# A change to a kernel

A Trainium2 kernel in raw Bass. Each change is traced through the code before it is run; then its result is given, and at the end why.

## The inputs

From the reference program:

~~~python
kernel_name = 'mk_gnn_resnorm_d4_gnn_r8_47b7a5'
~~~

The reference program's inputs, by name, type and shape:

~~~text
x: float32 [12500, 64]
src: int32 [412500]
dst: int32 [412500]
edge_attr_32: float32 [412500, 32]
edge_type_64: int32 [412500]
edge_weight1: float32 [412500, 1]
L0_gnn_basis: float32 [64, 64, 64]
L0_gnn_comp: float32 [64, 64]
L0_gnn_bias: float32 [64]
L0_gnn_res_w: float32 [64, 64]
L0_gnn_res_b: float32 [64]
L0_gnn_gamma: float32 [64]
L0_gnn_beta: float32 [64]
L1_gnn_W1: float32 [64, 128]
L1_gnn_b1: float32 [128]
L1_gnn_W2: float32 [128, 64]
L1_gnn_b2: float32 [64]
L2_gnn_mW1: float32 [160, 128]
L2_gnn_mb1: float32 [128]
L2_gnn_mW2: float32 [128, 64]
L2_gnn_mb2: float32 [64]
L2_gnn_uW1: float32 [128, 128]
L2_gnn_ub1: float32 [128]
L2_gnn_uW2: float32 [128, 64]
L2_gnn_ub2: float32 [64]
~~~

## The kernel

This version passes the check below. Parts that the changes do not touch are left out, as marked.

~~~python
import numpy as np
import concourse.bass as bass
from concourse import mybir
from contextlib import ExitStack
F32 = mybir.dt.float32
I32 = mybir.dt.int32
BF16 = mybir.dt.bfloat16
ALU = mybir.AluOpType
ACT = mybir.ActivationFunctionType
AX = mybir.AxisListType
N = 12500
E = 412500
P = 128
NT = 98
# ... lines 15 to 17 left out
KB = 26
EB = K * P
NB = 135
# ... lines 21 to 28 left out
KA = 30
NA = -(-E // (P * KA))
LA = -(-E // P) - (NA - 1) * KA
# ... lines 32 to 34 left out
W = 5
NH2 = NT // 2
HD = NH2 * P
GC = 5
GN = KA // GC
TR = KA // 3
TH = TR // 2
RS = GC * ((W + 1) * NT + P)
# ... lines 43 to 46 left out
def build(nc, x, xT, meta, metaA, dstp, d0, half, dstr, wgt, efT, base, basa, ident, iota, basis, compT, l0v, res_wT,
          W1, l1b1, W2, l1b2, mW1, mb1, mW2, mb2, uW1, ub1, uW2, ub2, out):
    ctx = ExitStack()
    with ctx:
# ... lines 51 to 61 left out
        idt = sb("idt", [P, P])
        io = sb("io", [P, P])
# ... lines 64 to 66 left out
        X = sb("X", [P, NT * 64])
# ... lines 68 to 71 left out
        halfi = sb("halfi", [1, 2 * NB + 4], I32)
# ... lines 73 to 80 left out
        big = sb("big", [P, 4 * KB * P])
        G = [big[:, j * KB * P:(j + 1) * KB * P] for j in range(2)]
        OH = [big[:, (j + 2) * KB * P:(j + 3) * KB * P] for j in range(2)]
# ... lines 84 to 86 left out
        PT_ = ctx.enter_context(nc.psum_tensor("ps", [P, 4096], F32))
        PS = [PT_[:, 512 * i:512 * (i + 1)] for i in range(8)]
        x3 = X[:, :].rearrange("p (t f) -> p t f", f=64)
        z65 = Z[:, :].rearrange("p (t f) -> p t f", f=65)
        z3 = z65[:, :, 0:64]
        B3 = [big[:, NT * 64 * q:NT * 64 * (q + 1)].rearrange("p (t f) -> p t f", f=64) for q in range(2)]
        def bc_f(v, t=NT, f=64):
            return v.unsqueeze(2).to_broadcast([P, t, f])
        def bc_t(v, t, f):
            return v.unsqueeze(1).to_broadcast([P, t, f])
# ... lines 97 to 109 left out
        used = []
        GENERAL = ["sa", "sb", "st", "sv", "su", "sn", "sz", "sl", "sq", "sr", "sx", "sw", "sk"]
        def edge_phase(names, body, *swdge):
            own = {n: ctx.enter_context(nc.semaphore(f"p{len(used)}_{n}")) for n in ("sg", "sh", "sc") + swdge}
            used.append(own)
# ... lines 115 to 138 left out
        def at(b, n):
            return type(b) is int and b == n
        def reg(e, v):
            return v if type(v) is int else e.snap(v)
# ... lines 143 to 152 left out
        def ytab(sm, block, s):
            def loc(name, shape, dt=F32):
                return s.enter_context(nc.sbuf_tensor(name, shape, dt))
            xt = [loc(f"xt{q}", [P, 4 * P]) for q in range(2)]
            xr = loc("xr", [P, 4 * P])
            xh = loc("xh", [P, 4 * P], BF16)
            xA = [loc(f"xA{q}", [P, 4 * P], BF16) for q in range(2)]
            xB = [loc(f"xB{q}", [P, 4 * P], BF16) for q in range(2)]
            R = [loc(f"R{q}", [P, 4096], BF16) for q in range(3)]
            st = [OH[0], G[0], OH[1], G[1]]
            Wt = [big[:, 8192 + c * 512:8704 + c * 512].rearrange("p (r o) -> p r o", o=8) for c in range(8)]
# ... lines 164 to 168 left out
            bas = big[0:64, 0:8192].rearrange("b (o i) -> b o i", i=P)
            cT = wA[0:64, 0:64]
            first_of = acc[:, 3 * NCA + 1:3 * NCA + 1 + NA]
            H = 2048
            LO, HI = slice(0, 64), slice(64, P)
            def wps(c):
                return PS[c][:, :].rearrange("p (o r) -> p r o", r=64)
            def store(e, t):
                for h in range(2):
                    u = 2 * t + h
                    e.wait_ge(sm["cv"], 2 * (u + 1))
                    e.wait_ge(sm["ca"], 2 * (u + 1))
                    e.dma_start(Yd[t * P:(t + 1) * P, h * H:(h + 1) * H], st[u % 4][:, 0:H]).then_inc(sm[f"y{u % 4}"], 16)
            @block.sync
            def _(e):
                def load(g):
                    t0, n = GRP[g]
                    if g >= 2:
                        e.wait_ge(sm["sp"], 7 * (g - 1))
                    for h in (LO, HI):
                        e.dma_start(xt[g % 2][h, 0:n * P], xT[:, t0 * P:(t0 + n) * P]).then_inc(sm[f"x{g % 2}"], 16)
                for q in range(4):
                    e.dma_start(big[0:64, 2048 * q:2048 * (q + 1)], basis[:, 2048 * q:2048 * (q + 1)]).then_inc(sm[f"wq{q}"], 16)
                load(0)
# ... lines 193 to 199 stand in the diff
                e.sem_inc(sm["go"], 1)
                e.dma_start(di, dstp).then_inc(sm["d"], 16)
                e.dma_start(d0i, d0.to_broadcast([P, NCA + 1])).then_inc(sm["d"], 16)
                for t in range(NT):
                    if t % 4 == 2 and t // 4 + 2 < len(GRP):
                        load(t // 4 + 2)
                    store(e, t)
                for u in range(4):
                    e.wait_ge(sm[f"y{u}"], 16 * len(range(u, 2 * NT, 4)))
            @block.gpsimd
            def _(e):
                link = chain(e, sm["sp"])
                flags = chain(e, sm["fl"])
                outside = (lambda: nc.gpsimd.tensor_copy(da, di),
                           lambda: nc.gpsimd.tensor_copy(df, d0i),
                           lambda: nc.gpsimd.tensor_tensor(lo_, da, df[:, 0:NCA], ALU.subtract),
                           lambda: nc.gpsimd.tensor_tensor(hi_, df[:, 1:NCA + 1], da, ALU.subtract),
                           lambda: nc.gpsimd.tensor_tensor(da, df[:, 1:NCA + 1], df[:, 0:NCA], ALU.subtract),
                           lambda: nc.gpsimd.tensor_scalar(da, da, (W + 1) / 2, None, ALU.subtract),
                           lambda: nc.gpsimd.tensor_tensor(da, da, da, ALU.mult),
                           lambda: nc.gpsimd.tensor_scalar(da, da, (W / 2) ** 2, None, ALU.is_gt),
# ... lines 221 to 225 left out
                           lambda: nc.gpsimd.tensor_tensor(lo_.rearrange("p (b k) -> p b k", k=KA),
                                                           df[:, 0:NCA].rearrange("p (b k) -> p b k", k=KA),
                                                           bc_f(first_of, NA, KA), ALU.subtract),
                           lambda: nc.gpsimd.tensor_scalar(lo_, lo_, P - W + 0.5, None, ALU.is_gt),
# ... lines 230 to 287 left out
            def _(e):
# ... lines 289 to 302 left out
                nc.vector.tensor_reduce(cnt, da, AX.X, ALU.add).then_inc(sm["fc"], 1)
# ... lines 304 to 307 left out
            def _(e):
                e.dma_start(cT, compT).then_inc(sm["wc"], 16)
                loads = [(vec(i), l0v[i:i + 1, :].to_broadcast([P, 64])) for i in range(4)]
                loads += [(vec(V_B1, 128), l1b1.to_broadcast([P, 128])), (vec(V_B2), l1b2.to_broadcast([P, 64])),
                          (vec(V_MB1, 128), mb1.to_broadcast([P, 128])), (vec(V_MB2), mb2.to_broadcast([P, 64])),
                          (vec(V_UB2), ub2.to_broadcast([P, 64]))]
                for d, sr in loads:
                    e.dma_start(d, sr).then_inc(sm["v"], 16)
                for c in range(10):
                    if c < 8:
                        e.wait_ge(sm["we"], c + 1)
                        nc.scalar.activation(R3[0][:, :, 8 * c:8 * c + 8], wps(c), ACT.Copy).then_inc(sm["w0"], 1)
                    if 1 <= c < 9:
                        e.wait_ge(sm["w1"], c)
                        nc.scalar.activation(R3[1][:, :, 8 * c - 8:8 * c], Wt[c - 1], ACT.Copy).then_inc(sm["w2"], 1)
                    if c >= 2:
                        e.wait_ge(sm["w3"], c - 1)
                        nc.scalar.activation(R3[2][LO, :, 8 * c - 16:8 * c - 8], Wt[c - 2][LO], ACT.Copy).then_inc(sm["ws"], 1)
                evac(e, 1, "ca", lambda d, sr: nc.scalar.activation(d, sr, ACT.Copy), range(NT))
                e.wait_ge(sm["v"], 16 * len(loads))
        phase(["wq0", "wq1", "wq2", "wq3", "wc", "we", "l", "go", "v", "w0", "w1", "w2", "w3", "ws", "x0", "x1", "sp", "d", "fl", "fc", "fm", "m", "cv", "ca", "y0", "y1", "y2", "y3"], ytab)
        def typed_pass(sm, block, s):
            table = Yd.rearrange("n (r o) -> (n r) o", o=64)
            def loc(name, shape, dt=F32):
                return s.enter_context(nc.sbuf_tensor(name, shape, dt))
            gv = [v.rearrange("p (k f) -> p k f", f=65) for v in (big[:, 0:KA * 65], loc("gv1", [P, KA * 65])[:, :])]
            o0, o1 = KA * 65, KA * 65 + KA * P
            oh = big[:, o0:o1].rearrange("p (k n) -> p k n", n=P)
# ... lines 336 to 345 stand in the diff
            chunks = [slice(GC * g, GC * (g + 1)) for g in range(GN)]
            ag = [PS[0][0:65, P * j:P * (j + 1)] for j in range(2)]
            pw = [PS[0][:, 2 * P + KA * j:2 * P + KA * (j + 1)] for j in range(2)]
            iof = PS[1][:, 0:W * NT]
            bank = [PS[2 + q][:, 0:W * NT].rearrange("p (d h c) -> p h d c", h=2, c=NH2) for q in range(6)]
            wgt_ = [mt[j][:, MA - KA:MA].bitcast(F32) for j in range(2)]
            def two(v):
                return v.rearrange("p (s k) -> p s k", k=KA)
            def sync(e):
                def load(b, j):
                    e.dma_start(mt[j][:, :], metaA[b]).then_inc(sm[f"m{j}"], 16)
                def store(b, j, i):
                    node = e.value_load(basea[0:1, bass.ds(b, 1)], min_val=0, max_val=N)
                    e.wait_ge(sm["cc"], KA * b + LA if at(b, NA - 1) else reg(e, KA * b + KA))
                    e.wait_ge(sm[f"o{1 - j}"], 32 * (i + j) + 32)
                    for h in range(2):
                        e.dma_start(Ah[h][:, bass.ds(node, P), :].rearrange("p n c -> p (n c)"),
                                    aj[j][:, HD * h:HD * (h + 1)]).then_inc(sm[f"o{j}"], 16)
                def turn(b, j, i):
                    if type(b) is not int or b + 2 < NA:
                        b = reg(e, b)
                        e.wait_ge(sm["pw"], reg(e, b + 1))
                        e.wait_ge(sm["pl"], reg(e, b + 1))
# ... lines 369 to 376 left out
            def gpsimd(e):
                def turn(b, j, i):
                    if not at(b, 0):
                        e.wait_ge(sm["pe"], reg(e, b))
                    e.wait_ge(sm["ix"], reg(e, b + 1))
                    e.sem_inc(sm["pool"], 1)
                    first, last = at(b, 0), at(b, NA - 1)
                    fourth, half = reg(e, TH * b - 1), reg(e, b)
                    for k in range(LA if last else KA):
                        if k == 15 and not first:
                            e.wait_ge(sm["cm0"], fourth)
                            e.sem_inc(sm["pool"], 1)
                        if k == 25 and not first:
                            e.wait_ge(sm["hs"], half)
                            e.sem_inc(sm["pool"], 1)
                        e.indirect_dma_start(
                            gv[j][:, k, 0:64], None, table,
                            bass.IndirectOffsetOnAxis(ap=ix[j][:, k:k + 1], axis=0)).then_inc(sm[f"g{j}"], 16)
                short_pairs(e, turn, NA)
            def vector(e):
                for h in range(4):
# ... lines 398 to 405 stand in the diff
                    e.wait_ge(sm[f"m{j}"], loaded)
                    nc.vector.scalar_tensor_tensor(out=ix[j][:, :], in0=mt[j][:, 0:KA], scalar=float(NR),
                                                   in1=mt[j][:, KA:2 * KA], op0=ALU.mult, op1=ALU.add).then_inc(sm["ix"], 1)
                    nc.vector.tensor_scalar(cl[j][:, 0:KA], mt[j][:, 0:KA], 7, None, ALU.logical_shift_right)
                    nc.vector.tensor_scalar(cl[j][:, KA:2 * KA], mt[j][:, 0:KA], P - 1, None, ALU.bitwise_and)
                    nc.vector.tensor_tensor(vw[j][:, 0:KA], mt[j][:, 2 * KA:3 * KA], mt[j][:, 3 * KA:4 * KA], ALU.subtract)
                    nc.vector.tensor_tensor(vw[j][:, KA:2 * KA], mt[j][:, 3 * KA + 1:4 * KA + 1], mt[j][:, 2 * KA:3 * KA],
                                            ALU.subtract)
                    nc.vector.tensor_tensor(rl[j][:, :], mt[j][:, 2 * KA:3 * KA], mt[j][:, 3 * KA:3 * KA + 1].to_broadcast([P, KA]),
                                            ALU.subtract).then_inc(sm["pr"], 1)
                    e.wait_ge(sm["pr"], n)
                    nc.vector.scalar_tensor_tensor(out=two(vw[j][:, :]), in0=two(vw[j][:, :]), scalar=float(NT),
# ... lines 418 to 429 stand in the diff
                    dst = acc[0:65, bass.ds(at, P)]
                    nc.vector.tensor_tensor(dst, dst, ag[j], ALU.add).then_inc(sm["acc"], 1)
                def weight(j):
                    nc.vector.tensor_copy(pw[j], wgt_[j]).then_inc(sm["pw"], 1)
                def places(j):
                    nc.vector.tensor_tensor(pl[j], mt[j][0:1, 3 * KA:4 * KA], mt[j][0:1, 3 * KA:3 * KA + 1].to_broadcast([1, KA]),
                                            ALU.subtract).then_inc(sm["pl"], 1)
# ... lines 437 to 476 stand in the diff
                short_pairs(e, turn, NA)
                e.wait_ge(sm["pe"], NA + 1)
                add(NA - 1, 1)
            def tensor(e):
                e.sem_inc(sm["pe"], 1)
                def turn(b, j, i):
                    first, last, b = at(b, 0), at(b, NA - 1), reg(e, b)
# ... lines 484 to 498 stand in the diff
                    kn = LA if last else KA
                    for k in range(kn):
                        mm = nc.tensor.matmul(ag[j], gv[j][:, k, :], oh[:, k, :], start=(k == 0), stop=(k == kn - 1))
                        if k == HS - 1:
                            mm.then_inc(sm["hs"], 1)
                    mm.then_inc(sm["pe"], 1)
                short_pairs(e, turn, NA)
            def scalar(e):
                e.sem_inc(sm["o0"], 32)
                e.sem_inc(sm["o1"], 32)
                def turn(b, j, i):
                    kn, first, second, b = LA if at(b, NA - 1) else KA, at(b, 0), at(b, 1), reg(e, b)
                    ready, copied = [reg(e, TH * b + h + 1) for h in range(TH)], KA * b
                    if second:
                        e.wait_ge(sm["zj"], 1)
                    e.wait_ge(sm[f"o{j}"], 32 * i + 32)
                    e.sem_inc(sm["ro"], 1)
                    e.wait_ge(sm["pl"], reg(e, b + 1))
                    e.sem_inc(sm["rp"], 1)
                    for k in range(kn):
                        t = k // 3
                        if k % 6 == 0:
                            v = nc.values_load_multi_w_load_instructions(
                                pl[j][0:1, k:k + 6], engines=[mybir.EngineType.Activation], min_val=0, max_val=P - W,
# ... lines 523 to 525 left out
                        if k or not first:
                            e.wait_ge(sm["cc"], copied + k)
                        nc.scalar.activation(aw[j][:, :, bass.ds(v[k % 6], W), :], bank[3 * (t % 2) + k % 3], ACT.Copy).then_inc(sm["cc"], 1)
# ... lines 529 to 531 left out
        def conv(table, tag, stores):
            def body(sm, block, s):
                wz = big[:, 0:NT * 96].bitcast(BF16).rearrange("p (t f) -> p t f", f=192)
                b0 = NT * 96 + HD // 2
                buf = [big[:, NT * 96:b0].bitcast(BF16),
                       s.enter_context(nc.sbuf_tensor(f"cb{tag}0", [P, HD], BF16))[:, :],
                       s.enter_context(nc.sbuf_tensor(f"cb{tag}1", [P, HD], BF16))[:, :],
                       Z[:, 0:HD // 2].bitcast(BF16)]
                rest = [s.enter_context(nc.sbuf_tensor(f"cr{tag}{j}", [P, PT * 64], F32))[:, :].rearrange("p (t f) -> p t f", f=64)
                        for j in range(2)]
                col = [v[:, 0:HD].rearrange("p (n c) -> p n c", c=NH2) for v in buf]
# ... lines 543 to 545 left out
                def load(e, h, b, j, i):
                    u = 2 * j + h
                    e.wait_ge(sm["fr"], 2 * b + (h + 1))
                    e.dma_start(buf[u][:, 0:HD], Ah[h][:, bass.ds(b * P, P), :].rearrange("p n c -> p (n c)")).then_inc(sm[f"w{u}"], 16)
# ... lines 550 to 563 left out
                def vector(e):
# ... lines 565 to 581 left out
                    def turn(b, j, i):
# ... lines 583 to 586 left out
                        nc.vector.tensor_reduce(tt[j], pa[j].rearrange("p (s f) -> p f s", s=3), AX.X,
# ... lines 588 to 590 left out
                def tensor(e):
                    e.sem_inc(sm["tr"], 2)
                    e.sem_inc(sm["fr"], 4)
                    def place(b, j):
# ... lines 595 to 597 left out
                        nc.tensor.transpose(pt[j], tt[j], idt[:, :]).then_inc(sm["tr"], 1)
# ... lines 599 to 629 left out
        def general(sm, table, typed, wide, stores=0):
# ... lines 631 to 639 left out
            def chunks(e, f):
# ... lines 641 to 646 left out
            def sync(e):
# ... lines 648 to 660 left out
                chunks(e, f)
# ... lines 662 to 667 left out
            def gpsimd(e):
# ... lines 669 to 686 left out
                chunks(e, f)
            def tensor(e):
                def f(b, k, c):
# ... lines 690 to 693 left out
                    nc.tensor.transpose(PS[0][:, 0:P], dB, idt[:, :]).then_inc(sm["st"], 1)
# ... lines 695 to 702 left out
                chunks(e, f)
                def g(t):
                    e.wait_ge(sm["sl"], t * 16 + 16)
                    nc.tensor.transpose(PS[3][:, 0:P], back, idt[:, :]).then_inc(sm["st"], 1)
                tiles(e, g)
            def vector(e):
# ... lines 709 to 713 left out
                ready(nc.vector.tensor_scalar(LT, io[:, :], pcol[:, :], None, ALU.is_lt))
                e.sem_inc(sm["sx"], 1)
                def f(b, k, c):
# ... lines 717 to 729 left out
                    nc.vector.tensor_copy(dB, dF.to_broadcast([P, P])).then_inc(sm["sb"], 1)
                    e.wait_ge(sm["st"], c + 1)
                    link(nc.vector.tensor_scalar(S, PS[0][:, 0:P], dF, None, ALU.is_equal))
                    link(nc.vector.tensor_tensor(tmp, S, LT, ALU.mult))
                    link(nc.vector.tensor_reduce(cN, tmp, AX.X, ALU.add))
# ... lines 735 to 750 left out
                chunks(e, f)
# ... lines 752 to 760 left out
        def ln_vector(e, link, sm, src, d, sq, pre=None):
            def step(p):
                if p < NPC:
# ... lines 764 to 766 left out
                    link(nc.vector.tensor_reduce(st1[:, c], src[:, c, :], AX.X, ALU.add))
                    nc.vector.scalar_tensor_tensor(out=d[:, c, :], in0=bc_f(st1[:, c], PT), scalar=-1.0 / 64,
                                                   in1=src[:, c, :], op0=ALU.mult, op1=ALU.add).then_inc(sm["ld"], 1)
                if p:
                    e.wait_ge(sm["lq"], p)
                    link(nc.vector.tensor_reduce(st2[:, PC[p - 1]], sq[:, PC[p - 1], :], AX.X, ALU.add))
                if p == NPC:
                    nc.vector.tensor_scalar(st2[:, :], st2[:, :], 1.0 / 64, EPS, ALU.mult, ALU.add).then_inc(sm["v"], 1)
            return step
        def ln_scalar(e, sm, d, sq, p):
            e.wait_ge(sm["ld"], p + 1)
            nc.scalar.activation(sq[:, PC[p], :], d[:, PC[p], :], ACT.Square).then_inc(sm["lq"], 1)
        def roots(e, sm, n, v):
            e.wait_ge(sm["v"], n)
            nc.scalar.activation(v, v, ACT.Sqrt).then_inc(sm["r"], 1)
        def dense0(sm, block, s):
            xt = OH[0][:, 0:1536].rearrange("p (a n) -> p a n", a=3)
            tr = OH[0][0:64, 1536:3072].rearrange("p (a n) -> p a n", a=3)
            junk = big[0:64, 0:2 * PT * P].rearrange("p (a n) -> p a n", a=2)
            cv = OH[1][0:64, 2600:2616]
            bias, resb, gam, bet, neg, mean, var, scl, sft = (cv[:, i:i + 1] for i in range(9))
            sums, sqs = OH[1][0:64, 2620:2645], OH[1][0:64, 2650:2657]
            dg1, dr = OH[1][:, 2800:2898], OH[1][:, 2900:2998]
            d3, sq3 = B3[1], B3[0]
            NG = len(GRP)
            def real(g):
                t0, n = GRP[g]
                return slice(t0 * P, min((t0 + n) * P, N))
            def at(p):
                return -(-PT * (p + 1) // 4) - 1
# ... lines 797 to 802 stand in the diff
                    if g >= 3:
                        e.wait_ge(sm["pe"], g - 2)
                    e.dma_start(xt[0:64, g % 3, 0:n * P], xT[:, t0 * P:(t0 + n) * P]).then_inc(sm[f"x{g % 3}"], 16)
                write_table(e, sm, Td)
            @block.tensor
            def _(e):
                e.wait_ge(sm["w"], 16)
                e.wait_ge(sm["one"], 3)
                for g, (t0, n) in enumerate(GRP):
                    e.wait_ge(sm[f"x{g % 3}"], 16 * (g // 3 + 1))
                    if g >= 3:
                        e.wait_ge(sm["rl"], g - 2)
                    nc.tensor.matmul(PS[g % 3][:, 0:n * P], wA[:, 0:128], xt[:, g % 3, 0:n * P],
                                     start=True, stop=True).then_inc(sm["pe"], 1)
                for g, (t0, n) in enumerate(GRP):
                    e.wait_ge(sm["sc"], g + 1)
                    if g >= 3:
                        e.wait_ge(sm["zx"], g - 2)
                    for t in range(n):
                        last = nc.tensor.transpose(PS[3 + g % 3][:, t * P:(t + 1) * P],
                                                   acc[:, (t0 + t) * P:(t0 + t + 1) * P], idt[:, :])
                    last.then_inc(sm["at2"], 1)
                to_acc(e, sm, 65)
            @block.vector
            def _(e):
                link = chain(e, sm["d"])
                for v in (xt[64:128, :, :], wA[64:128, 0:128], wA[0:64, 64:128]):
                    nc.vector.memset(v, 0.0).then_inc(sm["one"], 1)
                e.wait_ge(sm["cv"], 64)
                link(nc.vector.tensor_scalar(neg, bias, -1.0, None, ALU.mult))
                for g, (t0, n) in enumerate(GRP):
                    c = real(g)
                    e.wait_ge(sm["rl"], g + 1)
                    nc.vector.scalar_tensor_tensor(out=acc[0:64, c], in0=acc[0:64, c], scalar=neg,
                                                   in1=tr[:, g % 3, 0:c.stop - c.start], op0=ALU.max, op1=ALU.add,
                                                   accum_out=sums[:, g:g + 1]).then_inc(sm["y"], 1)
                e.wait_ge(sm["y"], NG)
                link(nc.vector.tensor_reduce(mean, sums, AX.X, ALU.add))
                nc.vector.tensor_scalar(mean, mean, -1.0 / N, None, ALU.mult).then_inc(sm["bd"], 1)
                e.wait_ge(sm["bq"], NPC)
                link(nc.vector.tensor_reduce(var, sqs, AX.X, ALU.add))
                nc.vector.tensor_scalar(var, var, 1.0 / N, EPS, ALU.mult, ALU.add).then_inc(sm["v"], 1)
                e.wait_ge(sm["r"], 1)
                e.wait_ge(sm["bd"], 1)
                link(nc.vector.reciprocal(var, var))
                link(nc.vector.tensor_tensor(scl, var, gam, ALU.mult))
# ... lines 849 to 854 stand in the diff
                    nc.vector.tensor_copy(deg[:, t0:t0 + n].unsqueeze(2), a[:, :, 64:65])
                    nc.vector.tensor_tensor(z3[:, t0:t0 + n, :], a[:, :, 0:64], x3[:, t0:t0 + n, :],
                                            ALU.add).then_inc(sm["zx"], 1)
                    for p in range(NPC):
                        if g == at(p):
                            e.wait_ge(sm["zx"], g + 1)
                            step(p)
                step(NPC)
                nc.vector.tensor_scalar(dg1, deg[:, :], 1.0, 1.0, ALU.add, ALU.max).then_inc(sm["dg"], 1)
                e.wait_ge(sm["dg"], 2)
                nc.vector.tensor_copy(z65[:, :, 64:65], dg1.unsqueeze(2))
                link(nc.vector.reciprocal(dinv[:, :], dg1))
                e.wait_ge(sm["r"], 2)
                link(nc.vector.reciprocal(st2[:, :], st2[:, :]))
                link(nc.vector.tensor_tensor(dr, st2[:, :], dinv[:, :], ALU.mult))
                for p in range(NPC):
                    nc.vector.tensor_tensor(z3[:, PC[p], :], d3[:, PC[p], :], bc_f(dr[:, PC[p]], PT),
                                            ALU.mult).then_inc(sm["tv"], 1)
                for p in range(NPC):
                    nc.vector.tensor_tensor(x3[:, PC[p], :], d3[:, PC[p], :], bc_f(st2[:, PC[p]], PT), ALU.mult)
                nc.vector.memset(acc[0:64, NP:ACCW], 0.0)
            @block.scalar
            def _(e):
# ... lines 878 to 895 left out
                for g, (t0, n) in enumerate(GRP):
                    c = slice(t0 * P, (t0 + n) * P)
                    nc.scalar.activation(acc[0:64, c], acc[0:64, c], ACT.Identity, bias=sft, scale=scl).then_inc(sm["sc"], 1)
                    for p in range(NPC):
                        if g == min(at(p) + 3, NG - 1):
                            ln_scalar(e, sm, d3, sq3, p)
                e.wait_ge(sm["dg"], 1)
                nc.scalar.activation(dg1, dg1, ACT.Sqrt).then_inc(sm["dg"], 1)
                roots(e, sm, 2, st2[:, :])
                acc_copies(e, sm, 65)
        def table_wait(e, sm, t_end):
            e.wait_ge(sm["tv"], (t_end + PT - 1) // PT)
# ... lines 908 to 912 left out
        def to_acc(e, sm, F):
            for g, (t0, n) in enumerate(GRP):
                table_wait(e, sm, t0 + n)
                if g >= 2:
                    e.wait_ge(sm["ac"], g - 1)
                for t in range(n):
                    last = nc.tensor.transpose(PS[6 + g % 2][0:F, t * P:(t + 1) * P], z65[:, t0 + t, 0:F], idt[:, :])
                last.then_inc(sm["at"], 1)
        def acc_copies(e, sm, F):
            for g, (t0, n) in enumerate(GRP):
                e.wait_ge(sm["at"], g + 1)
                nc.scalar.activation(acc[0:F, t0 * P:(t0 + n) * P], PS[6 + g % 2][0:F, 0:n * P],
                                     ACT.Copy).then_inc(sm["ac"], 1)
        def dense1(sm, block, s):
# ... lines 927 to 947 left out
            def _(e):
                e.wait_ge(sm["w"], 48)
                def first(g):
# ... lines 951 to 964 left out
                def third(g):
# ... lines 966 to 969 left out
                    for t in range(n):
                        last = nc.tensor.transpose(PS[4 + g % 2][0:64, t * P:(t + 1) * P], z3[:, t0 + t, :], idt[:, :])
                    last.then_inc(sm["t"], 1)
                for g in range(NG + 2):
                    for d, f in enumerate((first, second, third)):
# ... lines 975 to 977 left out
            def _(e):
# ... lines 979 to 981 left out
                for g, (t0, n) in enumerate(GRP):
                    e.wait_ge(sm["q"], g + 1)
                    r = PS[2 + g % 2][:, 0:n * 64].rearrange("p (t f) -> p t f", f=64)
                    nc.vector.tensor_tensor(z3[:, t0:t0 + n, :], r, bc_f(d2[:, t0:t0 + n], n, 64),
# ... lines 986 to 999 left out
        def dense1b(sm, block, s):
            xT2 = [wB[:, :], wC[:, :]]
            pq = [G[0][:, 1024 * q:1024 * q + 1024].rearrange("p (t f) -> p t f", f=256) for q in range(3)]
            sq3 = big[:, 3200:3200 + NT * 64].rearrange("p (t f) -> p t f", f=64)
# ... lines 1004 to 1021 left out
            def _(e):
                for g, (t0, n) in enumerate(GRP):
                    if g >= 2:
                        e.wait_ge(sm["ev"], g - 1)
                    for t in range(n):
                        last = nc.tensor.transpose(PS[g % 2][:, t * P:(t + 1) * P], acc[:, (t0 + t) * P:(t0 + t + 1) * P],
                                                   idt[:, :])
                    last.then_inc(sm["pe"], 1)
                e.wait_ge(sm["w"], 32)
                def tr(g):
# ... lines 1032 to 1035 left out
                    for t in range(n):
                        last = nc.tensor.transpose(PS[g % 2][0:64, t * P:(t + 1) * P], x3[:, t0 + t, :], idt[:, :])
# ... lines 1038 to 1054 left out
            def _(e):
# ... lines 1056 to 1058 left out
                for g, (t0, n) in enumerate(GRP):
                    e.wait_ge(sm["pe"], g + 1)
                    a = PS[g % 2][:, 0:n * P].rearrange("p (t f) -> p t f", f=P)[:, :, 0:64]
                    nc.vector.tensor_tensor(z3[:, t0:t0 + n, :], a, bc_f(dinv[:, t0:t0 + n], n, 64),
                                            ALU.mult).then_inc(sm["ev"], 1)
                e.wait_ge(sm["ev"], NG)
                e.wait_ge(sm["xb"], 1)
# ... lines 1066 to 1072 left out
                for p in range(NPC):
                    nc.vector.tensor_tensor(x3[:, PC[p], :], z3[:, PC[p], :], bc_f(st2[:, PC[p]], PT),
                                            ALU.mult).then_inc(sm["tv"], 1)
                for g, (t0, n) in enumerate(GRP):
# ... lines 1077 to 1080 left out
                    nc.vector.tensor_tensor(pq[g % 3][:, 0:n, 128:256], b,
                                            bc_t(vec(V_MB1, 128), n, P), ALU.add).then_inc(sm["eq"], 1)
            @block.gpsimd
            def _(e):
                nc.gpsimd.tensor_tensor(x3, x3, bc_t(vec(V_B2), NT, 64), ALU.add).then_inc(sm["xb"], 1)
# ... lines 1086 to 1107 left out
        def wide(sm, block, s):
# ... lines 1109 to 1124 left out
            def sync(e):
# ... lines 1126 to 1130 left out
                def load(b, j):
                    e.dma_start(dr[:, :], dstr[b].to_broadcast([HR, K * P])).then_inc(sm["dq"], 16)
                    e.dma_start(te[j][HR:P, :], efT[b].rearrange("f c n -> f (c n)")).then_inc(sm[f"f{j}"], 16)
                def turn(b, j, i):
                    if type(b) is not int or b + 2 < NB:
                        e.wait_ge(sm[f"g{j}"], 16 * K * i + 16 * K)
                        e.wait_ge(sm["rel"], reg(e, b + 1))
                        indices(b + 2, j)
                        e.wait_ge(sm["x2"], reg(e, b + 2))
# ... lines 1140 to 1150 left out
            def gpsimd(e):
                def turn(b, j, i):
                    if not at(b, 0):
                        e.wait_ge(sm["x2"], reg(e, b))
                    e.wait_ge(sm[f"m{j}"], 16 * i + 16)
                    e.sem_inc(sm["pool"], 1)
                    last, n = at(b, NB - 1), reg(e, b + 1)
# ... lines 1158 to 1165 left out
            def vector(e):
                e.sem_inc(sm["x2"], 1)
                nc.vector.tensor_copy(ioP, io[:, :]).then_inc(sm["io"], 1)
                def prep(j, loaded, n, row):
# ... lines 1170 to 1174 left out
                    nc.vector.tensor_tensor(rel[j][:, 0:K], mt[j][:, 2 * K:3 * K],
                                            mt[j][:, 3 * K:3 * K + 1].to_broadcast([P, K]), ALU.subtract).then_inc(sm["rel"], 1)
                    e.wait_ge(sm["rel"], n)
                    e.wait_ge(sm["dq"], row)
                    nc.vector.tensor_tensor(te[j][0:HR, :].rearrange("p (h n) -> p h n", h=2),
                                            dr[:, :].rearrange("p (h n) -> p h n", h=2),
                                            col.unsqueeze(2).to_broadcast([HR, 2, NH]), ALU.is_equal).then_inc(sm["ot"], 1)
                def targets(j):
                    nc.vector.tensor_tensor(oh[j], bc_t(ioP, K, P), bc_f(rel[j][:, 0:K], K, P),
                                            ALU.is_equal).then_inc(sm["oh"], 1)
# ... lines 1185 to 1191 left out
                def low(q, n):
                    e.wait_ge(sm[f"c{q}"], n)
                    nc.vector.tensor_tensor(part[q][:, 2], step3[q], part[q][:, 1], ALU.subtract).then_inc(sm[f"o{q}"], 1)
                def add_parts(b):
                    e.wait_ge(sm["ag"], b)
                    nc.vector.tensor_reduce(total[:, :], ag.rearrange("p (s f) -> p f s", s=3), AX.X,
                                            ALU.add).then_inc(sm["sm"], 1)
                def add(b, n):
                    at = e.value_load(basei[0:1, bass.ds(b, 1)], min_val=0, max_val=N)
                    e.wait_ge(sm["tr"], n)
                    dst = acc[:, bass.ds(at, P)]
                    nc.vector.tensor_tensor(dst, dst, turned, ALU.add).then_inc(sm["acc"], 1)
                def turn(b, j, i):
                    first, last, b = at(b, 0), at(b, NB - 1), reg(e, b)
                    n = reg(e, b + 1)
                    if not last:
                        prep(1 - j, 16 * (i + 1 + j), reg(e, b + 2), 16 * b + 32)
                    e.wait_ge(sm[f"g{j}"], 16 * K * i + 16 * (KL if last else K))
                    gather(0, j, n)
                    if last:
# ... lines 1212 to 1214 left out
                        low(0, n)
# ... lines 1216 to 1219 left out
                    if not first:
                        add_parts(b)
                    middle(1, n)
                    if not first:
                        add(b - 1, b)
                    low(0, n)
                    middle(2, n)
                    low(1, n)
                    low(2, n)
                    targets(1 - j)
                e.wait_ge(sm["io"], 1)
# ... lines 1231 to 1235 left out
            def scalar(e):
                def load(b, j):
                    for h in range(2):
                        at = e.value_load(halfi[0:1, bass.ds(2 * b + h, 1)], min_val=0, max_val=N)
                        e.dma_start(qw[j][h][0:HR, :], Qd[bass.ds(at, HR), :]).then_inc(sm[f"f{j}"], 16)
# ... lines 1241 to 1246 left out
                def turn(b, j, i):
                    n = reg(e, b + 1)
                    high(0, n)
                    if at(b, NB - 1):
# ... lines 1251 to 1254 left out
                    high(2, reg(e, b + 2))
# ... lines 1256 to 1262 left out
            def tensor(e):
# ... lines 1264 to 1269 left out
                def agg(j, q, chunks=K):
                    for c in range(C):
                        k = C * q + c
                        if k < chunks:
                            last = nc.tensor.matmul(ag, oh[j][:, k, :], parts[q][:, 3 * P * c:3 * P * (c + 1)],
                                                    start=(k == 0), stop=(k == chunks - 1))
                    if C * (q + 1) >= chunks:
                        last.then_inc(sm["ag"], 1)
                def turned_sum(n):
                    e.wait_ge(sm["sm"], n)
                    nc.tensor.transpose(turned, total[:, :], idt[:, :]).then_inc(sm["tr"], 1)
                def turn(b, j, i):
                    first, last, b = at(b, 0), at(b, NB - 1), reg(e, b)
                    nxt = 1 if at(b, NB - 2) else 0 if last else ST
                    n = reg(e, b + 1)
                    if not first:
# ... lines 1286 to 1302 left out
        def dense2(sm, block, s):
# ... lines 1304 to 1312 left out
            def at(p):
# ... lines 1314 to 1323 left out
            def _(e):
                e.wait_ge(sm["w"], 64)
                def first(g):
# ... lines 1327 to 1333 left out
                def second(g):
# ... lines 1335 to 1338 left out
                    for t in range(n):
                        last = nc.tensor.transpose(PS[2 + g % 2][:, t * P:(t + 1) * P], cat[g % 2][:, t, :], idt[:, :])
# ... lines 1341 to 1357 left out
                for g in range(NG + 3):
                    for d, f in enumerate((first, second, third, fourth)):
# ... lines 1360 to 1362 left out
            def _(e):
                for g, (t0, n) in enumerate(GRP):
# ... lines 1365 to 1367 left out
                    nc.gpsimd.tensor_tensor(c[:, 0:n, 64:128], bc_f(deg[:, t0:t0 + n], n, 64),
                                            bc_t(vec(V_MB2), n, 64), ALU.mult)
                    nc.gpsimd.tensor_copy(c[:, 0:n, 0:64], x3[:, t0:t0 + n, :])
                    nc.gpsimd.tensor_tensor(xu[:, t0:t0 + n, :], x3[:, t0:t0 + n, :], bc_t(vec(V_UB2), n, 64),
                                            ALU.add).then_inc(sm["cp"], 1)
            @block.vector
            def _(e):
                link = chain(e, sm["d"])
                def one(g):
# ... lines 1377 to 1389 left out
                for g in range(NG + 3):
                    if g < NG:
                        one(g)
                    if g >= 3:
                        four(g - 3)
                    for p in range(NPC):
                        if g == at(p):
# ... lines 1397 to 1411 left out
                for p in range(NPC):
                    nc.vector.tensor_tensor(x3[:, PC[p], :], z3[:, PC[p], :], bc_f(st2[:, PC[p]], PT),
                                            ALU.mult).then_inc(sm["tv"], 1)
            @block.scalar
            def _(e):
# ... lines 1417 to 1419 left out
                    e.wait_ge(sm["p2"], g + 1)
                    if g >= 2:
                        e.wait_ge(sm["p3"], g - 1)
                    nc.scalar.activation(cT[g % 2][:, 0:n * P], PS[2 + g % 2][:, 0:n * P], ACT.Copy).then_inc(sm["c2"], 1)
                def three(g):
                    n = GRP[g][1]
                    e.wait_ge(sm["p3"], g + 1)
                    if g >= 2:
                        e.wait_ge(sm["p4"], g - 1)
                    nc.scalar.activation(uh[g % 2][:, 0:n * P], PS[4 + g % 2][:, 0:n * P], ACT.Relu,
                                         bias=ubc).then_inc(sm["c3"], 1)
                for g in range(NG + 5):
                    if g < NG:
                        two(g)
                    if 1 <= g <= NG:
                        three(g - 1)
                    for p in range(NPC):
                        if g == at(p) + 2:
                            ln_scalar(e, sm, z3, sq3, p)
                e.wait_ge(sm["sv"], 1)
                roots(e, sm, 1, st2[:, :])
                roots(e, sm, 2, st2[:, :])
# ... lines 1442 to 1448 stand in the diff
        phase(["w", "zq", "oz", "ep", "eq", "o0", "o1", "o2", "pe", "ev", "xt", "xc", "pp", "d", "v", "r", "ld", "lq",
               "xb", "tv"], dense1b)
        edge_phase(["m0", "m1", "f0", "f1", "dq", "w", "io", "ot", "oh", "rel", "pool", "ag", "tr", "sm", "acc"] + [
            f"{n}{q}" for n in ("p", "x", "hi", "y", "c", "o") for q in range(3)], wide, "g0", "g1", "si")
        phase(["w", "o", "p1", "p2", "p3", "p4", "c1", "c2", "c3", "c4", "cp", "d", "v", "r", "ld", "lq",
               "sv", "tv"], dense2)
def _blocks(a, fill, NB=NB, K=K):
    full = np.empty(((NB + 2) * K * P,), a.dtype)
    full[:E], full[E:] = a.reshape(-1), fill
    return full.reshape(NB + 2, K, P).transpose(0, 2, 1)
def kernel(**inputs):
    import concourse.bacc as _bacc
    from concourse.bass_utils import run_bass_kernel_spmd as _run
    g = {k: np.asarray(v) for k, v in inputs.items()}
    src, dst, typ = (_blocks(g[n], f) for n, f in (("src", np.arange(NPAD + 2 * EB) * 97 % N), ("dst", FAR),
                                                   ("edge_type_64", 0)))
    srcA, dstA, typA = (_blocks(g[n], f, NA, KA) for n, f in (("src", np.arange(NPA + 2 * KA * P) * 97 % N), ("dst", FAR),
                                                              ("edge_type_64", 0)))
    xp = np.zeros((NP, 64), np.float32)
    xp[:N] = g["x"]
    ef = np.zeros(((NB + 2) * EB, 32), np.float32)
# ... lines 1470 to 1479 left out
    arrays = {
# ... lines 1481 to 1486 left out
        "half": d0[None, :(NB + 2) * K:K // 2],
# ... lines 1488 to 1493 left out
        "ident": np.eye(P, dtype=np.float32),
        "iota": np.tile(np.arange(P, dtype=np.float32), (P, 1)),
# ... lines 1496 to 1523 left out
~~~

## The check

Each version is built for the chip and then run in the instruction-level simulator with its race detector on. The run must end, and the outputs must be finite and agree with the reference within bounds. A version can fail by a data race, a semaphore race, a deadlock, NaN or inf, wrong values, a read of memory that it has not written, or a refusal by the build. The simulator fills memory that was never written with NaN and refuses most reads of bytes that still belong to an earlier tile. The race detector takes semaphore waits and drains, with what follows from them, as order. Queue order serves between TensorE's matmuls and transposes, except in the row-tile case below; on another engine it does not order a compute instruction's write after an earlier compute instruction's read, whatever the distance. It also counts as data races, when nothing orders them, two engines on one PSUM bank and 32-partition quadrant, reads included; two matmuls from different row tiles of one tiling mode into one bank and quadrant; and two Pool instructions in which different Q7 cores both read or both write the same 16 partitions, the cores being counted from each operand's start partition. A wait on an engine's compute instruction covers its earlier compute instructions. Most reads of SBUF or PSUM bytes last written under another tensor's name are refused, padding included.

## Change 1, to the kernel above

~~~diff
--- before.py
+++ after.py
@@ -193,7 +193,7 @@
                 load(1)
                 loads = [(pcol[:, :], iota[0:1, :].rearrange("a b -> b a")), (basea[:, :], basa.to_broadcast([P, NA + 1])),
                          (basei[:, :], base.to_broadcast([P, NB + 1])),
-                         (io[:, :], iota), (idt[:, :], ident), (halfi[:, :], half), (X[:, :], x)]
+                         (io[:, :], iota), (idt[:, :], ident), (halfi[:, :], half)]
                 for d, sr in loads:
                     e.dma_start(d, sr).then_inc(sm["l"], 16)
                 e.wait_ge(sm["l"], 16 * len(loads))
@@ -336,10 +336,13 @@
             aj = [Z[:, 0:HD].bitcast(BF16), big[:, o1:o1 + HD].bitcast(BF16)]
             aw = [a.rearrange("p (h d c) -> p h d c", h=2, c=NH2) for a in aj]
             pl = [loc(f"pl{j}", [1, KA], I32)[:, :] for j in range(2)]
-            ring = [loc(f"ring{j}", [P, RS], BF16) for j in range(3)]
-            one = [ring[j][:, 0:GC * W * NT].rearrange("p (k v) -> p k v", v=W * NT) for j in range(3)]
-            oex = [ring[j][:, GC * W * NT:GC * (W + 1) * NT].rearrange("p (k v) -> p k v", v=NT) for j in range(3)]
-            olo = [ring[j][:, GC * (W + 1) * NT:RS].rearrange("p (k v) -> p k v", v=P) for j in range(3)]
+            xb = X[:, :].bitcast(BF16)
+            slots = [loc(f"slot{g}", [P, RS], BF16)[:, :] for g in range(GN // 2)] + [
+                xb[:, RS * g:RS * (g + 1)] for g in range(GN // 2)]
+            one = [v[:, 0:GC * W * NT].rearrange("p (k v) -> p k v", v=W * NT) for v in slots]
+            oex = [v[:, GC * W * NT:GC * (W + 1) * NT].rearrange("p (k v) -> p k v", v=NT) for v in slots]
+            olo = [v[:, GC * (W + 1) * NT:RS].rearrange("p (k v) -> p k v", v=P) for v in slots]
+            over = [xb[:, RS * (GN // 2) + (NT + P) * j:RS * (GN // 2) + (NT + P) * (j + 1)] for j in range(2)]
             rl = [loc(f"rl{j}", [P, KA]) for j in range(2)]
             cl = [loc(f"cl{j}", [P, 2 * KA], I32) for j in range(2)]
             vw = [loc(f"vw{j}", [P, 2 * KA]) for j in range(2)]
@@ -398,8 +401,7 @@
                     n = min(P, W * NT - P * h)
                     nc.vector.tensor_scalar(iof[:, P * h:P * h + n], io[:, 0:n], float(P * h), None,
                                             ALU.add).then_inc(sm["io"], 1)
-                nc.vector.memset(oex[2][:, GC - 1, :], 0.0).then_inc(sm["io"], 1)
-                nc.vector.memset(olo[2][:, GC - 1, :], 0.0).then_inc(sm["io"], 1)
+                nc.vector.memset(over[1], 0.0).then_inc(sm["io"], 1)
                 for j in range(2):
                     nc.vector.memset(gv[j][:, :, 64:65], 1.0).then_inc(sm["io"], 1)
                 def prep(b, j, loaded, n):
@@ -418,12 +420,16 @@
                                                    in1=bc_t(cl[j][:, 0:KA], 2, KA), op0=ALU.mult,
                                                    op1=ALU.add).then_inc(sm["vw"], 1)
                 def group(j, g, n):
-                    r, k = g % 3, chunks[g]
+                    k = chunks[g]
                     m = k.stop - k.start
-                    nc.vector.tensor_tensor(one[r][:, 0:m, :], bc_t(iof, m, W * NT), bc_f(vw[j][:, k], m, W * NT), ALU.is_equal)
-                    nc.vector.tensor_tensor(oex[r][:, 0:m, :], bc_t(iof[:, 0:NT], m, NT),
+                    nc.vector.tensor_tensor(one[g][:, 0:m, :], bc_t(iof, m, W * NT), bc_f(vw[j][:, k], m, W * NT), ALU.is_equal)
+                    if g == GN - 1:
+                        nc.vector.tensor_scalar(over[j][:, 0:NT], iof[:, 0:NT], vw[j][:, 2 * KA - 1:2 * KA], None, ALU.is_equal)
+                        nc.vector.tensor_tensor(over[j][:, NT:NT + P], iof[:, 0:P],
+                                                cl[j][:, 2 * KA - 1:2 * KA].to_broadcast([P, P]), ALU.is_equal)
+                    nc.vector.tensor_tensor(oex[g][:, 0:m, :], bc_t(iof[:, 0:NT], m, NT),
                                             bc_f(vw[j][:, KA:2 * KA][:, k], m, NT), ALU.is_equal)
-                    nc.vector.tensor_tensor(olo[r][:, 0:m, :], bc_t(iof[:, 0:P], m, P),
+                    nc.vector.tensor_tensor(olo[g][:, 0:m, :], bc_t(iof[:, 0:P], m, P),
                                             bc_f(cl[j][:, KA:2 * KA][:, k], m, P), ALU.is_equal).then_inc(sm[f"gb{g}"], 1)
                 def add(b, j):
                     at = e.value_load(basea[0:1, bass.ds(b, 1)], min_val=0, max_val=N)
@@ -437,40 +443,38 @@
                 def turn(b, j, i):
                     first, last, b = at(b, 0), at(b, NA - 1), reg(e, b)
                     n = reg(e, b + 1)
-                    used = [(0, reg(e, TH * b - 1)), (0, reg(e, TH * b)), (0, reg(e, TH * b + 1)), (1, reg(e, TH * b + 1)),
-                            (1, reg(e, TH * b + 2)), (1, reg(e, TH * b + 3))]
+                    used = [(1, reg(e, TH * b - 4)), (1, reg(e, TH * b - 3)), (1, reg(e, TH * b - 2)), (0, reg(e, TH * b - 1)),
+                            (0, reg(e, TH * b)), (1, reg(e, TH * b))]
                     kn = LA if last else KA
                     def columns(g):
                         if GC * g < kn:
-                            if g >= 2 or not first:
+                            if not first:
                                 e.wait_ge(sm[f"cm{used[g][0]}"], used[g][1])
                             group(j, g, n)
                     e.wait_ge(sm["vw"], n)
                     columns(0)
                     if not first:
                         e.wait_ge(sm["mul"], b)
+                    columns(1)
                     if not last:
                         prep(b + 1, 1 - j, 16 * (i + 1 + j), reg(e, b + 2))
-                    columns(1)
+                        weight(1 - j)
+                    for g in range(2, GN):
+                        columns(g)
+                    if first:
+                        nc.vector.memset(big[:, o1:o1 + HD], 0.0).then_inc(sm["zj"], 1)
                     e.wait_ge(sm["pe"], n)
                     nc.vector.tensor_tensor(oh[:, 0:kn, :], bc_t(iof[:, 0:P], kn, P), bc_f(rl[j][:, 0:kn], kn, P), ALU.is_equal)
-                    columns(2)
                     if not first:
                         add(b - 1, 1 - j)
                     if not last:
-                        weight(1 - j)
                         if not first:
                             e.wait_ge(sm["cc"], reg(e, KA * b))
                         places(1 - j)
-                    columns(3)
-                    columns(4)
-                    columns(5)
-                    if first:
-                        nc.vector.memset(big[:, o1:o1 + HD], 0.0).then_inc(sm["zj"], 1)
                     e.wait_ge(sm[f"g{j}"], 16 * KA * i + 16 * kn)
                     nc.vector.tensor_tensor(gv[j][:, 0:kn, 0:64], gv[j][:, 0:kn, 0:64], bc_f(pw[j][:, 0:kn], kn, 64),
                                             ALU.mult).then_inc(sm["mul"], 1)
-                e.wait_ge(sm["io"], 8)
+                e.wait_ge(sm["io"], 7)
                 prep(0, 0, 16, 1)
                 weight(0)
                 places(0)
@@ -484,15 +488,18 @@
                     n, free = reg(e, b + 1), [reg(e, KA * b + 3 * (t - 1)) for t in range(TR)]
                     for k in range(LA if last else KA):
                         g, c, t = k // GC, k % GC, k // 3
-                        r = g % 3
                         q = 2 + 3 * (t % 2) + k % 3
                         if c == 0:
                             e.wait_ge(sm[f"gb{g}"], n)
                         if k % 3 == 0 and (t >= 2 or not first):
                             e.wait_ge(sm["cc"], free[t])
-                        nc.tensor.matmul(PS[q][:, 0:W * NT], olo[r][:, c, :], one[r][:, c, :], start=True, stop=False)
-                        pr, pc = (r, c - 1) if c else ((r + 2) % 3, GC - 1)
-                        mm = nc.tensor.matmul(PS[q][:, 0:NT], olo[pr][:, pc, :], oex[pr][:, pc, :], start=False, stop=True)
+                        nc.tensor.matmul(PS[q][:, 0:W * NT], olo[g][:, c, :], one[g][:, c, :], start=True, stop=False)
+                        if k:
+                            pr, pc = (g, c - 1) if c else (g - 1, GC - 1)
+                            low, extra = olo[pr][:, pc, :], oex[pr][:, pc, :]
+                        else:
+                            low, extra = over[1 - j][:, NT:NT + P], over[1 - j][:, 0:NT]
+                        mm = nc.tensor.matmul(PS[q][:, 0:NT], low, extra, start=False, stop=True)
                         if k % 3 == 2 or k == (LA if last else KA) - 1:
                             mm.then_inc(sm[f"cm{t % 2}"], 1)
                     e.wait_ge(sm["mul"], n)
@@ -797,6 +804,7 @@
             @block.sync
             def _(e):
                 e.dma_start(wA[0:64, 0:64], res_wT).then_inc(sm["w"], 16)
+                e.dma_start(X[:, :], x).then_inc(sm["xl"], 16)
                 for i in range(4):
                     e.dma_start(cv[:, i:i + 1], l0v[i:i + 1, :].rearrange("a b -> b a")).then_inc(sm["cv"], 16)
                 for g, (t0, n) in enumerate(GRP):
@@ -849,6 +857,7 @@
                 nc.vector.scalar_tensor_tensor(out=sft, in0=mean, scalar=scl, in1=bet, op0=ALU.mult,
                                                op1=ALU.add).then_inc(sm["ss"], 1)
                 step = ln_vector(e, link, sm, z3, d3, sq3)
+                e.wait_ge(sm["xl"], 16)
                 for g, (t0, n) in enumerate(GRP):
                     e.wait_ge(sm["at2"], g + 1)
                     a = PS[3 + g % 3][:, 0:n * P].rearrange("p (t f) -> p t f", f=P)
@@ -1442,7 +1451,7 @@
         edge_phase(["m0", "m1", "o0", "o1", "ix", "pool", "mul", "pe", "io", "pw", "pr", "vw", "acc", "pl", "cc", "zj", "ro", "rp", "hs"] + [
             f"{n}{t}" for n, c in (("cm", 2), ("gb", GN)) for t in range(c)], typed_pass, "g0", "g1")
         phase(["w", "x0", "x1", "x2", "one", "cv", "pe", "rl", "y", "bd", "bq", "ss", "sc", "at2", "zx", "d", "v", "r", "ld", "lq",
-               "dg", "tv", "o", "at", "ac"], dense0)
+               "dg", "tv", "o", "at", "ac", "xl"], dense0)
         edge_phase(["w0", "w1", "w2", "w3", "fr", "s1", "s2", "s3", "s5", "rt", "ce", "ct", "tr"], conv(Td, 0, 16 * NPC))
         phase(["w", "zw", "o", "p", "q", "t", "h", "z", "c", "a"], dense1)
         edge_phase(["w0", "w1", "w2", "w3", "fr", "s1", "s2", "s3", "s5", "rt", "ce", "ct", "tr"], conv(Ud, 1, 16 * (NPC + 13)))
~~~

### Trace

1. The diff, hunk by hunk.
   - ytab sync: the `X` load leaves the `sm["l"]` list.
   - typed_pass buffers: `ring` (3) becomes `slots` (3 local, 3 views of `X` in BF16) plus `over` (2 views of `X`).
   - Vector set-up: two memsets become one on `over[1]`.
   - `group`: indexes by `g`, and also writes `over[j]` when g = 5.
   - Vector `turn`: new `used` counts; `weight(1 - j)`, the columns and the `zj` memset move ahead of the `pe` wait; the `io` target becomes 7.
   - Tensor `turn`: reads slot `g`, and `over[1 - j]` at k = 0.
   - dense0: `X` is loaded with `xl`, vector waits for it, and the name is added to the phase list.

2. Sizes. KA = 30, GC = 5, GN = 6, TR = 10, TH = 5, NT = 98, W*NT = 490. NA = 108 and LA = 3223 - 107*30 = 13. RS = 5*(6*98 + 128) = 3580. `X` has 6272 fp32, or 12544 BF16. Three slots take 10740 and two `over` views of 226 end at 11192, which fits. Local tensors stay at three of RS, so space does not grow.

3. Set-up counts. The `iof` loop gives 4 increments (widths 128, 128, 128, 106), `memset(over[1], 0.0)` gives 1 and the `gv` memsets give 2. The sum is 7, equal to `e.wait_ge(sm["io"], 7)`.

4. Does the first overflow read meet written bytes? Block 0 has j = 0, so k = 0 reads `over[1]`. Its memset precedes the `io` wait, and tensor waits for `gb0` >= 1, raised after that wait. In block 1, `over[0]` was written in group 5 of block 0 before the `gb5` increment that tensor waited for at k = 25. The column `2 * KA - 1` is chunk 29 of the second half, the same element that `oex` and `olo` use. One `over` write takes an fp32 `[P,1]` scalar; the other takes one PSUM input and one SBUF input. Both are legal VectorE forms.

5. Are slots freed correctly? For groups 0 to 4, a slot's last reader in block b-1 is the first chunk of the next group. Group 0 is read at k = 5, t = 1, so cm1 = 5(b-1)+1 = 5b-4. Group 1: k = 10, t = 3, cm1 5b-3. Group 2: k = 15, t = 5, cm1 5b-2. Group 3: k = 20, t = 6, cm0 5b-1. Group 4: k = 25, t = 8, cm0 5b. Group 5: k = 29, t = 9, cm1 5b. All six match `used`. In the last block only groups 0 to 2 exist (0, 5, 10 < 13), and none needs a later count. `over[j]` rewritten in block b was read at k = 0 of block b-1, which the cm1 wait for group 5 covers.

6. Are the vector engine's own write-after-read cases kept? `prep(b + 1, 1 - j)` overwrites `vw[1-j]` and `cl[1-j]`, read by the groups of block b-1. It still follows `e.wait_ge(sm["mul"], b)`, whose increment is the final vector instruction of turn b-1. That wait covers those reads, and also the old read of `pw[1-j]`.

7. The moved `weight(1 - j)` writes `pw[1-j]`, which is `PS[0][:, 2 * P + KA * j:...]`. The same bank holds `ag = [PS[0][0:65, P * j:...]`, the target of tensor's aggregate matmuls. Previously the copy stood behind `e.wait_ge(sm["pe"], n)`. With the initial `e.sem_inc(sm["pe"], 1)`, the value b+1 means that the aggregates of blocks 0 to b-1 have ended. The aggregate of block b cannot start until `mul` reaches b+1, at the end of this vector turn. So TensorE was out of bank 0 over that whole window. The question is whether anything else gives that order now.

8. By hand, b = 0: `weight(1)` runs with no earlier aggregate, and block 0's aggregate waits for `mul` >= 1, raised later. No clash occurs.
   b = 1 (j = 1): at the end of turn 0, `mul` becomes 1. Tensor finishes block 0's placement, passes `e.wait_ge(sm["mul"], n)` with n = 1 and issues 30 matmuls into `ag[0]`, partitions 0 to 64 of bank 0. Vector passes columns(0), `mul` >= 1, columns(1) and prep, then issues `weight(0)`, which writes all 128 partitions of bank 0. Both sides are released by the same value of `mul`, with `pe` >= 2 not yet waited for.

9. Could another wait close it? The columns(1) wait is `cm1` >= 5b-3 = 2, raised by a placement matmul at t = 3 of block 0, ahead of the aggregate in tensor order. In `prep`, the `m{j}` wait covers a metadata load; sync's printed waits before such a load are `pw` and `pl`, with some lines left out. `pr` is vector's own. `hs` is raised inside the aggregate but is waited for by Pool, and no printed line carries it back to vector before this copy. In the other direction, tensor's aggregate of block b-1 waits only for `mul` = b and does not wait for `pw` from this turn. Neither access is ordered before the other.

10. The columns do not cause a second overlap: the Trainium skill's PSUM page states that two engines on the same bank and quadrant at once collide, even at disjoint columns. `iof` in bank 1 is read by vector only, while placement uses banks 2 to 7, so moving columns ahead of `pe` is harmless. `oh`, `add` and the `gv` multiply stay behind `pe`. At b = 1 the overlap is at quadrants 0, 1 and 2 of bank 0, since `ag` reaches partition 64.

11. Remaining places. The `zj` memset writes `big` from o1 upwards, away from `oh`, and block 1's scalar turn waits for `zj`. In dense0, `xl` reaches 16 and vector waits for it before reading `x3`; the name is declared. The `l` wait uses `len(loads)`, so it follows the shorter list. Any further user of `X` in ytab would stand in left-out lines.

12. Weighing. Buffer reuse, counts and the `X` reload hold as printed. The early `weight(1 - j)` leaves DVE writes and PE writes on bank 0 unordered from block 1 on, in every middle turn and on every schedule that the detector considers. The expected first failure is a PSUM bank data race in typed_pass.

Verdict before the run: it fails with a data race (chance of passing: 4 in 100).

### Result

The version failed with a data race.

~~~text
PsumBankConflict: PSUM bank conflict (core 0): DVE WRITE(ps) and the earlier PE WRITE(ps) both use PSUM bank 0, partitions 0-31, and nothing orders them: the earlier instruction is PE instruction #2507 and engine DVE is only synchronized with PE instructions through #2441.
Prior Instruction I-8037 :  PE Matmult out=[dt.float32@ps_set:[[4096, 65], [1, 128]]] in=[dt.float32@big_set+5662:[[13312, 128], [1, 128]], dt.float32@big_set+1885:[[13312, 128], [1, 65]]] start_tensor_calc=False stop_tensor_calc=True tile_size=(128, 128) tile_position=(0, 0)  update:S[pe]++1
Current Instruction I-7491 : DVE TensorCopy out=[dt.float32@ps_set+256:[[4096, 128], [1, 30]]] in=[dt.float32@mt0_set+121:[[151, 128], [1, 30]]]  update:S[pw]++1
~~~

## Trying a fix

Step 8 found this fault. In the message, the PE write is block 0's last aggregate matmul: `big` offset 5662 is 1950 + 29 * 128. The DVE write at offset 256 is `pw[0]`, fed from `mt0` by block 1's `weight(0)`, which needs `pe` >= 2.

~~~diff
--- before.py
+++ after.py
@@ -459,5 +459,4 @@
                     if not last:
                         prep(b + 1, 1 - j, 16 * (i + 1 + j), reg(e, b + 2))
-                        weight(1 - j)
                     for g in range(2, GN):
                         columns(g)
@@ -469,4 +468,5 @@
                         add(b - 1, 1 - j)
                     if not last:
+                        weight(1 - j)
                         if not first:
                             e.wait_ge(sm["cc"], reg(e, KA * b))
~~~

The copy again follows `pe` >= b + 1, so the aggregate of block b-1 has ended. The next aggregate needs `mul` >= b + 1, raised after the copy. The `pw` count stays one per block, and the early columns need only placement of block b-1, so no wait cycle appears. The six slots and the `over` views remain. The remaining risk is a second fault resting on left-out lines, such as another use of `X`, which weighs little. Chance of passing: 90 in 100.

The patched version passed the check.

The run confirms that the copy behind the `pe` wait cures the bank 0 race; the patched version was not run on a chip. It gives up only the early place of `weight(1 - j)`; the slots, `over` views, early columns and later `X` load stay, though no run tested them alone.

## Why change 1 failed

The deciding rule, one bank and quadrant for one engine at a time, is in the check and on the Trainium skill's PSUM page. Before the change, `pe` >= b + 1 ended the earlier aggregates, and the next needed `mul` = b + 1, raised later on vector. That page says that a colliding VectorE write is mostly dropped, so on a chip the copied weights could be lost where the two overlap (not run).

The trace in hindsight. Steps 7 and 8 hold and decided it: bank 0 shared by `pw` and `ag`, and at b = 1 both sides released by the same `mul`. Step 9's `cm1` >= 2, whose second increment comes at k = 11, agrees with the message: 18*2 placement and 30 aggregate matmuls follow it, 66 in all, and 2507 - 2441 = 66.

Step 9 leaned on sync lines partly left out, and the message settles that they give no order. Step 11 left users of `X` in ytab open. The patched version keeps the slots, the overflow buffers and the later `X` load and passes, which settles those for the simulator only. The trace named no second fault, and the run showed none.

To carry over. When a PSUM access, read or write, is moved ahead of a semaphore wait, list every access by another engine to the same bank and quadrant, even at disjoint columns, and check which remaining wait orders the two.
